# A change to a kernel

A Trainium2 kernel in raw Bass for eight cores. Each change is traced through the code before it is run; then its result is given, and at the end why.

## The inputs

From the reference program:

~~~python
kernel_name = 'mk_seq_postln_d1_jaxref_1024_58aef8'
def setup_inputs(seed: int = 0):
    np.random.seed(seed)
    _w = jnp.asarray
    def _L0_attn_setup():
        import jax, jax.numpy as jnp
        import numpy as np
        B, S, D, H = (2, 2048, 1024, 16)
        HD = D // H
        def _rope_cos_sin(seq_len, head_dim, base=10000.0):
            i = jnp.arange(head_dim // 2, dtype=jnp.float32)
            theta = base ** (-2.0 * i / head_dim)
            m = jnp.arange(seq_len, dtype=jnp.float32)
            ang = jnp.outer(m, theta)
            return (jnp.cos(ang), jnp.sin(ang))
        def _apply_rope(x, cos, sin):
            xr = x[..., 0::2]
            xi = x[..., 1::2]
            c = cos[None, :, None, :]
            s = sin[None, :, None, :]
            out_r = xr * c - xi * s
            out_i = xr * s + xi * c
            return jnp.stack([out_r, out_i], axis=-1).reshape(x.shape)
        key = jax.random.key(seed)
        ks = jax.random.split(key, 7)
        sc = 1.0 / np.sqrt(D)
        return {'x': jax.random.normal(ks[0], (B, S, D), dtype=jnp.float32), 'wq_w': jax.random.normal(ks[1], (D, D), dtype=jnp.float32) * sc, 'wq_b': jax.random.normal(ks[2], (D,), dtype=jnp.float32) * 0.01, 'wk_w': jax.random.normal(ks[3], (D, D), dtype=jnp.float32) * sc, 'wk_b': jax.random.normal(ks[4], (D,), dtype=jnp.float32) * 0.01, 'wv_w': jax.random.normal(ks[5], (D, D), dtype=jnp.float32) * sc, 'wv_b': jax.random.normal(ks[6], (D,), dtype=jnp.float32) * 0.01}
    _L0_attn_in = _L0_attn_setup()
    def _L0_ffn_setup():
        import jax, jax.numpy as jnp
        import numpy as np
        FP8_MAX = 448.0
        SCALE = 1.0
        _FP8_DTYPE = getattr(jnp, 'float8_e4m3fn', jnp.float16)
        def quantize_e4m3(t, scale):
            return jnp.clip(t / scale, -FP8_MAX, FP8_MAX).astype(_FP8_DTYPE)
        key = jax.random.key(seed)
        kx, kw = jax.random.split(key)
        B, N, C, F = (8, 4096, 1024, 1024)
        x = jax.random.normal(kx, (B, N, C), dtype=jnp.float32)
        weight = jax.random.normal(kw, (F, C), dtype=jnp.float32) * 0.02
        bias = jnp.zeros((F,), dtype=jnp.float32)
        return {'x': x, 'weight': weight, 'bias': bias}
    _L0_ffn_in = _L0_ffn_setup()
    _d = {
        "L0_attn_x": _L0_attn_in["x"],
        "L0_attn_wq_w": _L0_attn_in["wq_w"],
        "L0_attn_wq_b": _L0_attn_in["wq_b"],
        "L0_attn_wk_w": _L0_attn_in["wk_w"],
        "L0_attn_wk_b": _L0_attn_in["wk_b"],
        "L0_attn_wv_w": _L0_attn_in["wv_w"],
        "L0_attn_wv_b": _L0_attn_in["wv_b"],
        "L0_ffn_weight": _L0_ffn_in["weight"],
        "L0_ffn_bias": _L0_ffn_in["bias"],
    }
    _x0 = _d["L0_attn_x"]
    _d["L0_attn_x"] = jax.random.normal(jax.random.fold_in(jax.random.key(seed), 1), (8, 2048, 1024), dtype=_x0.dtype)
    del _x0
    return _d
~~~

## The kernel

This version passes the check below. Parts that the changes do not touch are left out, as marked.

~~~python
import numpy as np
import ml_dtypes
import concourse.bass as bass
import concourse.mybir as mybir
from concourse.bass_utils import run_bass_kernel_spmd
from contextlib import ExitStack
F32 = mybir.dt.float32
BF16 = mybir.dt.bfloat16
F8 = mybir.dt.float8e4
AF = mybir.ActivationFunctionType
ALU = mybir.AluOpType
B, S, D, H, HD = 8, 2048, 1024, 16, 64
NT = S // 128
NC = D // 128
NP = H // 2
SHIFT = -8.0
EPS = 1e-5
SWAP = [k ^ 1 for k in range(32)]
NB = 32
NSTEP = NB * NT
SPLIT = 28
def block_of(b):
    if b < 16:
        return b // 8, (b % 8) // 2, b % 2
    if b < SPLIT:
        return 2 + b % 4 // 2, (b - 16) // 4, b % 2
    return 2 + b % 2, 3, (b - SPLIT) // 2
def q_block(p, c):
    return 8 * (p // 2) + 2 * c + p % 2 if p < 4 else 16 + 4 * c + p - 4
JOBS = []
JIDX = {}
FILL = {}
JEND = {}
MMS = {"K": 8, "Q": 8, "V": 16, "T": 4, "F": 8}
def place(job, n0, n1):
    j = len(JOBS)
    JOBS.append(job)
    JIDX[job] = j
    total = MMS[job[0]]
    lo = 0
    for n in range(n0, n1):
        hi = total * (n - n0 + 1) // (n1 - n0)
        if hi > lo:
            FILL.setdefault(n, []).append((j, lo, hi))
            lo = hi
    JEND[j] = n1 - 1
def place_run(jobs, n0, n1):
    ticks = 8 * len(jobs)
    t = 0
    for n in range(n0, n1):
        end = ticks * (n - n0 + 1) // (n1 - n0)
        while t < end:
            job, lo = jobs[t // 8], t % 8
            hi = min(8, lo + end - t)
            w = MMS[job[0]] // 8
            if lo == 0:
                JIDX[job] = len(JOBS)
                JOBS.append(job)
            j = JIDX[job]
            FILL.setdefault(n, []).append((j, lo * w, hi * w))
            t += hi - lo
            if hi == 8:
                JEND[j] = n
for _lo in range(0, 8, 2):
    for _job in (("K", 0, 0), ("Q", 0, 0)):
        if _lo == 0:
            JIDX[_job] = len(JOBS)
            JOBS.append(_job)
            JEND[JIDX[_job]] = -1
        FILL.setdefault(-1, []).append((JIDX[_job], _lo, _lo + 2))
for _n, _jobs in ((0, [("V", 0, 0), ("V", 0, 1)]), (1, [("K", 1, 0)]),
                  (2, [("Q", 1, 0), ("K", 0, 1)]), (3, [("V", 0, 2), ("V", 0, 3)]), (4, [("K", 1, 1)]),
                  (5, [("Q", 0, 1)]), (6, [("K", 0, 2)]), (7, [("V", 0, 4), ("V", 0, 5)]), (8, [("K", 1, 2)]),
                  (9, [("Q", 1, 1)]), (10, [("K", 0, 3)]), (11, [("V", 0, 6), ("V", 0, 7)]), (12, [("K", 1, 3)])):
    for _job in _jobs:
        place(_job, _n, _n + 1)
FIRST = len(JOBS)
_run = [("Q", _p, _c) for _c in (2, 3) for _p in (0, 1)]
for _g in (1, 2):
    _run += [("K", 2 * _g, _c) for _c in range(4)] + [("Q", 2 * _g, 0)] + [("V", _g, _i) for _i in range(8)]
    _run += [("K", 2 * _g + 1, _c) for _c in range(4)] + [("Q", 2 * _g + 1, 0)]
    if _g == 1:
        _run += [("Q", _p, _c) for _c in range(1, 4) for _p in (2, 3)]
place_run(_run, 13, 256)
_run = [("K", 6, _c) for _c in range(4)] + [("Q", 6, 0)] + [("V", 3, _i) for _i in range(8)]
_run += [("K", 7, _c) for _c in range(4)] + [("Q", 7, 0)]
place_run(_run, 256, 304)
place_run([("Q", _p, 1) for _p in range(4, 8)], 304, 332)
GROUPS = []
BN1, YQ, Y1, BN2, OUT, RS1, RS2 = {}, {}, {}, {}, {}, {}, {}
def at(table, n, what):
    table.setdefault(n, []).append(what)
def layernorm1(tiles, bn, rs, y):
    GROUPS.append(tuple(tiles))
    at(RS1, rs, len(GROUPS) - 1)
    for k, t in enumerate(tiles):
        at(BN1, min(bn + k, 514), t)
        at(Y1, min(y + k, 517), t)
def transpose(t, n):
    place(("T", t, 0), n, n + 1)
    place(("T", t, 1), n, n + 1)
def second(t, bn, rs, out):
    at(BN2, bn, t)
    at(RS2, rs, t)
    at(OUT, out, t)
for _t, _n in ((0, 322), (2, 330), (4, 386), (6, 396), (8, 450), (10, 458), (12, 482)):
    layernorm1((_t, _t + 1), _n, _n + 4, _n + 5)
def tile(t, n, a, b):
    for half in range(2):
        place(("T", t + 1, half), n, n + a)
        place(("F", t, half), n + a, n + a + b)
        n += a + b
place(("T", 0, 0), 333, 335)
# ... lines 114 to 132 left out
tile(12, 506, 1, 2)
place(("F", 13, 0), 512, 513)
place(("F", 13, 1), 515, 516)
for _t in range(12):
    _n = JEND[JIDX["F", _t, 1]]
    second(_t, _n + 1, _n + 4, _n + 5)
second(12, 512, 514, 515)
second(13, 517, 518, 519)
TAIL = 14
layernorm1((14, 15), 514, 515, 517)
for _t in (14, 15):
    at(YQ, 516, _t)
    transpose(_t, 518)
for _k, _t in enumerate((14, 15)):
    for _c2 in range(2):
        place(("F", _t, _c2), 519 + _k, 520 + _k)
    second(_t, 519 + _k, 520 + _k, 521 + _k)
NEND = 527
EVAC = {}
for _j in range(len(JOBS)):
    at(EVAC, JEND[_j], _j)
GROUP_OF = {t: gi for gi, ts in enumerate(GROUPS) for t in ts}
def on_act(j):
    kind = JOBS[j][0]
    return (j < FIRST and kind in "KQ" and j != 1) or (kind == "T" and JOBS[j][1] >= TAIL and JOBS[j][2] == 1)
def in_scores(j):
    return JOBS[j][0] == "T" and JOBS[j][1] >= TAIL
BANK, BEFORE = {}, {}
# ... lines 161 to 164 left out
DVE_EVACS = np.cumsum([0 if on_act(j) else 1 for j in range(len(JOBS))]).tolist()
ACT_EVACS = np.cumsum([1 if on_act(j) else 0 for j in range(len(JOBS))]).tolist()
UNITS = [j for j, job in enumerate(JOBS) if job[0] in "KQ"]
UNIT = {JOBS[j]: u for u, j in enumerate(UNITS)}
PV_AT = {}
for _n in range(NSTEP + 2):
# ... lines 171 to 175 left out
NORM_AT = {16 * (b + 1) + 1: b for b in range(NB)}
NRM_READ, NRM_DONE = [], []
for _b in range(NB):
    _base = NRM_DONE[-1] if _b else 0
    NRM_READ.append(_base + (3 if _b >= SPLIT else 2))
    NRM_DONE.append(NRM_READ[-1] + 1)
NQ = 16
QUANT_AT = {60 + 12 * q: q for q in range(NQ)}
def needs(t):
    return 19 + 4 * (t // 4) if t < 12 else 29 + 2 * ((t - 12) // 2)
def build_nc():
    nc = bass.Bass("TRN2", target_bir_lowering=False)
    def hin(name, shape, dt=F32):
        return nc.dram_tensor(name, list(shape), dt, kind="ExternalInput").ap()
    x_h = hin("x", (4, 128, 4, D))
    xt_h = hin("xTc", (4, 128, NC, 512))
# ... lines 192 to 198 left out
    bf_h = hin("bfrep", (128, D))
    tab_h = hin("tab", (128, 4, 2, 512), BF16)
    eyb_h = hin("eyebf", (128, 128), BF16)
    out_h = nc.dram_tensor("out", [S, D], F32, kind="ExternalOutput").ap()
    base = 16512
    top = [base]
    def sb(name, shape, dt=F32, offset=None):
        size = int(np.prod(shape[1:])) * {F32: 4, BF16: 2, F8: 1}[dt]
        if offset is None:
            offset = top[0]
            top[0] += (size + 31) // 32 * 32
        return nc.alloc_sbuf_tensor_at(name, list(shape), dt, offset=offset)
    eyebf = sb("eyebf_s", (128, 128), BF16)
# ... lines 212 to 215 left out
    bn = sb("bn", (128, 8, 12))
    mv = sb("mv", (128, 8, 2))
    lnv = sb("lnv", (128, 8))
    rstd = sb("rstd", (128, 8))
    nmr = sb("nmr", (128, 8))
    xr = sb("xr", (128, NT, D))
    xT_at = top[0]
    xT = sb("xT", (128, 4, NC, 512), BF16)
    kT = sb("kT", (128, 2, 2, S), BF16)
    qT = sb("qT", (128, 8, 512), BF16)
    va = sb("va", (128, 2, NT, 260), BF16)
    tab = sb("tab_s", (128, 4, 2, 512), BF16)
    PT = sb("PT", (128, 4, 1024), BF16)
    wk = sb("wk", (128, 2, NC, 128), BF16)
    wq = sb("wq", (128, 4, NC, 128), BF16)
    wv_at = top[0]
    wv = sb("wv", (128, NC, 256), BF16)
    wfq = sb("wfq", (128, NC, D), BF16)
    bv_s = sb("bv_s", (128, D))
    wst_at = top[0]
    wst = sb("wst", (128, 2, 512))
    w16 = sb("w16", (128, 512))
    w8 = sb("w8", (128, 3, 512), F8)
    wd = sb("wd", (128, 512), BF16)
    on_s = sb("on_s", (128, 512))
    raw = sb("raw", (128, 2, 512), BF16)
    t1 = sb("t1", (128, 2, 512), BF16)
    t2 = sb("t2", (128, 2, 512), BF16)
    t3 = sb("t3", (128, 2, 512), BF16)
    assert top[0] <= 229344, top[0]
    zf = sb("zf", (128, 4, D), offset=xT_at)
    bf_s = sb("bf_s", (128, D), offset=wv_at)
    yqT = sb("yqT", (128, 2, NC, 128), BF16, offset=wst_at)
    yq8 = sb("yq8", (128, 2, D), F8, offset=wst_at + 4096)
    with ExitStack() as ctx:
        ps_sc = ctx.enter_context(nc.psum_tensor("ps_sc", [128, 2, 1024], F32))
        ps_pv = ctx.enter_context(nc.psum_tensor("ps_pv", [128, 2, 512], F32))
        ps_j = ctx.enter_context(nc.psum_tensor("ps_j", [128, 2, 512], F32))
        def sem(name):
            return ctx.enter_context(nc.semaphore(name))
        ld_bias, ld_eye, ld_bf, ld_wv, ld_bvr = map(sem, ("ld_bias", "ld_eye", "ld_bf", "ld_wv", "ld_bvr"))
        ld_bv0 = sem("ld_bv0")
        ld_tab = [sem("ld_tab%d" % c) for c in range(4)]
        ld_wk = [sem("ld_wk%d" % c) for c in range(2)]
        ld_wq = [sem("ld_wq%d" % c) for c in range(4)]
        ld_x0 = [sem("ld_x0_%d" % k) for k in range(4)]
        ld_x = [sem("ld_x%d" % c) for c in range(4)]
        ld_xr = [sem("ld_xr%d" % c) for c in range(4)]
        ld_wf = [sem("ld_wf%d" % c) for c in range(2)]
        ones_ok, eye8_ok, warm_ok = map(sem, ("ones_ok", "eye8_ok", "warm_ok"))
        job_mm, dve_out, act_out = map(sem, ("job_mm", "dve_out", "act_out"))
        rope = sem("rope")
        sc_done, exp_done, pv_done, nrm = map(sem, ("sc_done", "exp_done", "pv_done", "nrm"))
        wq_dve = sem("wq_dve")
        bn1, rs1, y_ok, yq_pool, yq_dve, ybf = map(sem, ("bn1", "rs1", "y_ok", "yq_pool", "yq_dve", "ybf"))
        bn2, rs2, nm_ok, o_act = map(sem, ("bn2", "rs2", "nm_ok", "o_act"))
        st_out = [sem("st_out%d" % c) for c in range(4)]
        block = ctx.enter_context(nc.Block())
        def bank_of(j):
            if in_scores(j):
                _, t, half = JOBS[j]
                return ps_sc.ap()[:, t - TAIL, half * 512:half * 512 + 512]
            return ps_j.ap()[:, BANK[j], :]
        def evicted(e, j):
            if on_act(j):
                e.wait_ge(act_out, ACT_EVACS[j])
            else:
                e.wait_ge(dve_out, DVE_EVACS[j])
        def bank_free(e, j):
            if in_scores(j):
                e.wait_ge(exp_done, NSTEP)
            elif BEFORE[j] is not None:
                evicted(e, BEFORE[j])
        def yq_ready(e, i):
            if i < TAIL:
                e.wait_ge(yq_pool, i + 1)
            else:
                e.wait_ge(yq_dve, i - TAIL + 1)
        @block.sync
        def _(e):
            e.dma_start(out=bk_s[:], in_=bk_h).then_inc(ld_bias, 16)
            e.dma_start(out=bq_s[:], in_=bq_h).then_inc(ld_bias, 16)
            e.wait_ge(ld_x0[0], 16)
            e.dma_start(out=tab[:, 0], in_=tab_h[:, 0]).then_inc(ld_tab[0], 16)
            e.wait_ge(ld_x0[3], 16)
            e.dma_start(out=bv_s[:, 0:256], in_=bv_h[:, 0:256]).then_inc(ld_bv0, 16)
            e.wait_ge(ld_wq[1], 16)
            e.dma_start(out=tab[:, 1], in_=tab_h[:, 1]).then_inc(ld_tab[1], 16)
            e.wait_ge(ld_x[1], 16)
            e.dma_start(out=tab[:, 2], in_=tab_h[:, 2]).then_inc(ld_tab[2], 16)
            e.wait_ge(ld_x[2], 16)
            e.dma_start(out=tab[:, 3], in_=tab_h[:, 3]).then_inc(ld_tab[3], 16)
            e.wait_ge(ld_x[3], 16)
            e.dma_start(out=bv_s[:, 256:1024], in_=bv_h[:, 256:1024]).then_inc(ld_bvr, 16)
            e.dma_start(out=eyebf[:], in_=eyb_h).then_inc(ld_eye, 16)
            def load_wf(q):
                if q >= 2:
                    e.wait_ge(wq_dve, 6 * (q - 2) + 4)
                e.dma_start(out=wst[:, q % 2, :], in_=wf_h[q]).then_inc(ld_wf[q % 2], 16)
            e.wait_ge(sc_done, 40)
            load_wf(0)
            load_wf(1)
            for q in range(2, NQ):
                load_wf(q)
            e.wait_ge(job_mm, JIDX["V", 3, 7] + 1)
            e.dma_start(out=bf_s[:], in_=bf_h).then_inc(ld_bf, 16)
            for i in range(NT):
                e.wait_ge(o_act, i + 1)
                e.dma_start(out=out_h[i * 128:(i + 1) * 128, :], in_=zf[:, i % 4, :]).then_inc(st_out[i % 4], 16)
            for c in range(4):
                e.wait_ge(st_out[c], 64)
        @block.gpsimd
        def _(e):
            e.dma_start(out=wk[:, 0], in_=wk_h[0]).then_inc(ld_wk[0], 16)
            e.dma_start(out=xT[:, 0, 0:2], in_=xt_h[0, :, 0:2]).then_inc(ld_x0[0], 16)
            e.dma_start(out=wq[:, 0], in_=wq_h[0]).then_inc(ld_wq[0], 16)
            for k in range(1, 4):
                e.dma_start(out=xT[:, 0, 2 * k:2 * k + 2], in_=xt_h[0, :, 2 * k:2 * k + 2]).then_inc(ld_x0[k], 16)
            e.dma_start(out=wv[:], in_=wv_h[0]).then_inc(ld_wv, 16)
            e.dma_start(out=wk[:, 1], in_=wk_h[1]).then_inc(ld_wk[1], 16)
            e.dma_start(out=wq[:, 1], in_=wq_h[1]).then_inc(ld_wq[1], 16)
            e.memset(va.ap().rearrange("p b t (h d) -> p (b t h) d", d=65)[:, :, 64:65], 1.0).then_inc(ones_ok, 1)
            for c in range(1, 4):
                e.dma_start(out=xT[:, c], in_=xt_h[c]).then_inc(ld_x[c], 16)
            for c in range(4):
                e.dma_start(out=xr[:, 4 * c:4 * c + 4, :], in_=x_h[c]).then_inc(ld_xr[c], 16)
            def load_k(p):
                e.wait_ge(job_mm, JIDX["K", p - 2, 3] + 1)
                e.dma_start(out=wk[:, p % 2], in_=wk_h[p]).then_inc(ld_wk[p % 2], 16)
            def load_q(p):
                if p >= 4:
                    e.wait_ge(job_mm, JIDX["Q", p - 4, 3] + 1)
                e.dma_start(out=wq[:, p % 4], in_=wq_h[p]).then_inc(ld_wq[p % 4], 16)
            for g in range(1, 4):
                load_k(2 * g)
                e.wait_ge(job_mm, JIDX["V", g - 1, 7] + 1)
                e.dma_start(out=wv[:], in_=wv_h[g]).then_inc(ld_wv, 16)
                load_k(2 * g + 1)
                load_q(2 * g)
                load_q(2 * g + 1)
            e.wait_ge(wq_dve, 6 * NQ)
            for gi, ts in enumerate(GROUPS):
                for i in ts:
                    e.wait_ge(y_ok, i + 1 if i < TAIL else NT)
                    if i < TAIL:
                        if i >= 2:
                            e.wait_ge(job_mm, JIDX["T", i - 2, 1] + 1)
                        e.tensor_copy(yq8[:, i % 2, :], xr[:, i, :], saturate=False).then_inc(yq_pool, 1)
                if gi == 0:
                    e.wait_ge(ld_bf, 16)
                for i in ts:
                    if i < TAIL:
                        e.wait_ge(yq_pool, i + 1)
                    e.tensor_add(xr[:, i, :], xr[:, i, :], bf_s[:]).then_inc(ybf, 1)
        @block.tensor
        def _(e):
            e.wait_ge(ones_ok, 1)
            def job_part(j, lo, hi):
# ... lines 374 to 378 left out
                if kind in "KQ":
                    _, p, c = job
                    w = wk[:, p % 2] if kind == "K" else wq[:, p % 4]
                    if lo == 0:
                        if kind == "K":
                            e.wait_ge(ld_wk[p % 2], 16 * (p // 2 + 1))
                        else:
                            e.wait_ge(ld_wq[p % 4], 16 * (p // 4 + 1))
                        if c:
                            e.wait_ge(ld_x[c], 16)
                    for cc in range(lo, hi):
                        if j == 0 and cc % 2 == 0:
                            e.wait_ge(ld_x0[cc // 2], 16)
                        i = e.matmul(ps, w[:, cc, :], xT[:, c, cc, :],
                                     start=(cc == 0), stop=(cc == NC - 1))
                elif kind == "V":
                    _, g, v = job
# ... lines 396 to 399 left out
                    for m in range(lo, hi):
                        st, cc = 2 * v + m // 8, m % 8
                        i = e.matmul(ps[:, (m // 8) * 256:(m // 8 + 1) * 256],
                                     xT[:, st // 4, cc, (st % 4) * 128:(st % 4 + 1) * 128], wv[:, cc, :],
                                     start=(m == 0), stop=(m == 15), skip_group_check=True)
                elif kind == "T":
                    _, t, half = job
                    if lo == 0:
                        yq_ready(e, t)
                        e.wait_ge(eye8_ok, 1)
                    for m in range(lo, hi):
                        ct = 4 * half + m
                        i = e.matmul(ps[:, m * 128:(m + 1) * 128], yq8[:, t % 2, ct * 128:(ct + 1) * 128],
                                     eye8[:], start=True, stop=True)
                else:
                    _, t, c2 = job
                    if lo == 0:
                        evicted(e, JIDX["T", t, 0])
                        evicted(e, JIDX["T", t, 1])
                        e.wait_ge(wq_dve, 6 * NQ)
                    for cc in range(lo, hi):
                        i = e.matmul(ps, yqT[:, t % 2, cc, :], wfq[:, cc, c2 * 512:(c2 + 1) * 512],
                                     start=(cc == 0), stop=(cc == NC - 1))
                if hi == total:
                    i.then_inc(job_mm, 1)
            def scores(n):
                b, kt = n // NT, n % NT
                g, qc, hp = block_of(b)
                if n >= 2:
                    e.wait_ge(exp_done, n - 1)
                if b < SPLIT:
                    if kt == 0:
                        e.wait_ge(rope, 4 * (UNIT["Q", 2 * g + hp, qc] + 1))
                    if kt % 4 == 0 and qc == 0:
                        e.wait_ge(rope, 4 * (UNIT["K", 2 * g + hp, kt // 4] + 1))
                    for half in range(2):
                        r0 = half * 64
                        i = e.matmul(ps_sc[:, n % 2, half * 512:(half + 1) * 512],
                                     kT[r0:r0 + 64, g % 2, hp, kt * 128:(kt + 1) * 128],
                                     qT[r0:r0 + 64, q_block(2 * g + hp, qc) % 8, :],
                                     start=True, stop=True, tile_position=(r0, 0))
                else:
                    q0 = 256 * hp
                    if kt == 0:
                        e.wait_ge(rope, 4 * (UNIT["Q", 2 * g, qc] + 1))
                        e.wait_ge(rope, 4 * (UNIT["Q", 2 * g + 1, qc] + 1))
                    for m in range(4):
                        pr, half = m // 2, m % 2
                        r0 = half * 64
                        i = e.matmul(ps_sc[:, n % 2, half * 512 + pr * 256:half * 512 + pr * 256 + 256],
                                     kT[r0:r0 + 64, g % 2, pr, kt * 128:(kt + 1) * 128],
                                     qT[r0:r0 + 64, q_block(2 * g + pr, qc) % 8, q0:q0 + 256],
                                     start=True, stop=True, tile_position=(r0, 0))
                i.then_inc(sc_done, 1)
            def pv(n):
                b, kt = n // NT, n % NT
# ... lines 456 to 478 left out
        def _(e):
            def rstd_of(mv_sem, mv_count, s0, k, rs_sem, rs_count):
                e.wait_ge(mv_sem, mv_count)
                e.activation(lnv[:, s0:s0 + k], mv[:, s0:s0 + k, 1], AF.Ln, bias=EPS, scale=1.0).then_inc(rs_sem, 1)
                e.wait_ge(rs_sem, rs_count + 1)
                e.activation(rstd[:, s0:s0 + k], lnv[:, s0:s0 + k], AF.Exp, bias=0.0, scale=-0.5).then_inc(rs_sem, 1)
            e.wait_ge(warm_ok, 1)
            e.activation(lnv[:, 0:1], lnv[:, 0:1], AF.Exp, bias=0.0, scale=1.0)
            for n in range(-1, NEND):
                if 0 <= n < NSTEP:
                    e.wait_ge(sc_done, n + 1)
                    if n >= 4:
                        e.wait_ge(pv_done, n - 3)
                    e.activation(PT[:, n % 4, :], ps_sc[:, n % 2, :], AF.Exp,
                                 bias=SHIFT, scale=0.125).then_inc(exp_done, 1)
                for j in EVAC.get(n, ()):
                    if on_act(j):
                        e.wait_ge(job_mm, j + 1)
                        if JOBS[j][0] == "T":
                            _, t, half = JOBS[j]
                            e.wait_ge(job_mm, JIDX["F", t - 2, 1] + 1)
                            e.activation(yqT.ap()[:, t % 2, 4 * half:4 * half + 4, :],
                                         bank_of(j).rearrange("p (c t) -> p c t", t=128),
                                         AF.Copy, bias=0.0, scale=1.0).then_inc(act_out, 1)
                        else:
                            kind, p, c = JOBS[j]
                            u = UNIT[JOBS[j]]
                            if u == 0:
                                e.wait_ge(ld_bias, 32)
                            if u >= 2:
                                e.wait_ge(rope, 4 * (u - 2) + 2)
                            bias_s = bk_s if kind == "K" else bq_s
                            e.activation(raw[:, u % 2, :], bank_of(j), AF.Identity,
                                         bias=bias_s[:, p:p + 1], scale=1.0).then_inc(act_out, 1)
                for gi in RS1.get(n, ()):
                    ts = GROUPS[gi]
                    rstd_of(bn1, 3 * (ts[-1] + 1), ts[0] % 4, len(ts), rs1, 2 * gi)
                for t in RS2.get(n, ()):
                    rstd_of(bn2, 3 * (t + 1), 4 + t % 4, 1, rs2, 2 * t)
                for i in OUT.get(n, ()):
                    s = 4 + i % 4
                    e.wait_ge(nm_ok, i + 1)
                    e.activation(zf[:, i % 4, :], zf[:, i % 4, :], AF.Identity,
                                 bias=nmr[:, s:s + 1], scale=rstd[:, s:s + 1]).then_inc(o_act, 1)
        @block.vector
        def _(e):
            e.memset(lnv[:, 0:1], 0.0).then_inc(warm_ok, 1)
            def evac(j):
                job = JOBS[j]
                kind = job[0]
                ps = bank_of(j)
                e.wait_ge(job_mm, j + 1)
                if kind in "KQ":
                    _, p, c = job
                    u = UNIT[job]
                    if u == 1:
                        e.wait_ge(ld_bias, 32)
                    else:
                        e.wait_ge(rope, 4 * (u - 2) + 2)
                    bias_s = bk_s if kind == "K" else bq_s
                    e.tensor_scalar_add(raw[:, u % 2, :], ps, bias_s[:, p:p + 1]).then_inc(dve_out, 1)
                elif kind == "V":
                    _, g, v = job
                    if g == 0:
                        e.wait_ge(ld_bv0, 16)
                    else:
                        e.wait_ge(ld_bvr, 16)
                    if g >= 2:
                        e.wait_ge(pv_done, 128 * (g - 1))
                    e.wait_ge(ones_ok, 1)
                    dst = va.ap()[:, g % 2, 2 * v:2 * v + 2, :].rearrange("p t (h d) -> p t h d", d=65)[:, :, :, 0:64]
                    bv = bv_s.ap()[:, g * 256:(g + 1) * 256].rearrange("p (o h d) -> p o h d", o=1, d=64)
                    e.tensor_add(dst, ps.rearrange("p (t h d) -> p t h d", t=2, d=64),
                                 bv.to_broadcast([128, 2, 4, 64])).then_inc(dve_out, 1)
                elif kind == "T":
                    _, t, half = job
                    if t >= 2:
                        e.wait_ge(job_mm, JIDX["F", t - 2, 1] + 1)
                    elif t == 0:
                        e.wait_ge(wq_dve, 6 * NQ)
                    e.tensor_copy(yqT.ap()[:, t % 2, 4 * half:4 * half + 4, :],
                                  ps.rearrange("p (c t) -> p c t", t=128)).then_inc(dve_out, 1)
                else:
                    _, t, c2 = job
                    e.wait_ge(ybf, t + 1)
                    if t >= 4:
                        e.wait_ge(st_out[t % 4], 16 * (t // 4))
                    e.tensor_add(zf[:, t % 4, c2 * 512:(c2 + 1) * 512], ps,
                                 xr[:, t, c2 * 512:(c2 + 1) * 512]).then_inc(dve_out, 1)
            def rope_unit(u):
                kind, p, c = JOBS[UNITS[u]]
                g = p // 2
                evicted(e, UNITS[u])
                e.wait_ge(ld_tab[c], 16)
                if u >= 2:
                    e.wait_ge(rope, 4 * (u - 1))
                e.tensor_mul(t1[:, u % 2, :], raw[:, u % 2, :], tab[:, c, 0, :]).then_inc(rope, 1)
                e.tensor_mul(t2[:, u % 2, :], raw[:, u % 2, :], tab[:, c, 1, :]).then_inc(rope, 1)
                e.wait_ge(rope, 4 * u + 2)
                e.stream_shuffle(t3.ap()[:, u % 2, :].bitcast(F32), t2.ap()[:, u % 2, :].bitcast(F32),
                                 mask=SWAP).then_inc(rope, 1)
                e.wait_ge(rope, 4 * u + 3)
                if kind == "K":
                    if g >= 2:
                        e.wait_ge(sc_done, 128 * (g - 1))
                    dst = kT[:, g % 2, p % 2, c * 512:(c + 1) * 512]
                else:
                    if g >= 1:
                        e.wait_ge(sc_done, 16 * (q_block(p, c) - 7))
                    dst = qT[:, q_block(p, c) % 8, :]
                e.tensor_add(dst, t1[:, u % 2, :],
                             t3[:, u % 2, :]).then_inc(rope, 1)
            def norm(b):
                g, qc, hp = block_of(b)
                k = NRM_DONE[b - 1] if b else 0
                rc = rc_s.ap().rearrange("p (h t one) -> p h t one", h=2, one=1)
                acc = ps_pv.ap()[:, :, 0:260].rearrange("p h (t d) -> p h t d", d=65)
                e.wait_ge(pv_done, (b + 1) * NT)
                if b:
                    e.wait_ge(nrm, k)
                e.reciprocal(rc, acc[:, :, :, 64:65]).then_inc(nrm, 1)
                e.wait_ge(nrm, k + 1)
                if b < SPLIT:
                    on = on_s.ap().rearrange("p (h t d) -> p h t d", h=2, t=4)
                    e.tensor_mul(on, acc[:, :, :, 0:64], rc.to_broadcast([128, 2, 4, 64])).then_inc(nrm, 1)
                    e.wait_ge(nrm, k + 2)
                    e.wait_ge(ld_xr[qc], 16)
                    c0 = (4 * g + 2 * hp) * 64
                    xsl = xr.ap()[:, qc * 4:qc * 4 + 4, c0:c0 + 128].rearrange("p t (h d) -> p h t d", h=2)
                    e.tensor_add(xsl, xsl, on).then_inc(nrm, 1)
                else:
                    on = on_s.ap().rearrange("p (q r h d) -> p h r q d", q=2, r=2, h=2)
                    for h in range(2):
                        e.tensor_mul(on[:, h], acc[:, h, :, 0:64].rearrange("p (r q) d -> p r q d", r=2),
                                     rc[:, h].rearrange("p (r q) one -> p r q one", r=2).to_broadcast(
                                         [128, 2, 2, 64])).then_inc(nrm, 1)
                    e.wait_ge(nrm, k + 3)
                    t0 = 12 + 2 * hp
                    xsl = xr[:, t0:t0 + 2, g * 256:(g + 1) * 256]
                    e.tensor_add(xsl, xsl, on_s.ap().rearrange("p (q c) -> p q c", q=2)).then_inc(nrm, 1)
            def quant(q):
                w = wst[:, q % 2, :]
                k = 6 * q
                e.wait_ge(ld_wf[q % 2], 16 * (q // 2 + 1))
                if q:
                    e.wait_ge(wq_dve, k)
                e.tensor_scalar(w16[:], w, 0.0625, 28.0, ALU.mult, ALU.min).then_inc(wq_dve, 1)
                e.tensor_scalar(w8[:, 0, :], w, 1.0, -1.0, ALU.min, ALU.max, saturate=False).then_inc(wq_dve, 1)
                e.wait_ge(wq_dve, k + 1)
                e.tensor_scalar(w8[:, 1, :], w16[:], -28.0, 1.0, ALU.max, ALU.mult,
                                saturate=False).then_inc(wq_dve, 1)
                e.tensor_scalar(w8[:, 2, :], w16[:], 0.0625, -0.0625, ALU.min, ALU.max,
                                saturate=False).then_inc(wq_dve, 1)
                e.wait_ge(wq_dve, k + 4)
                e.tensor_sub(wd[:], w8[:, 1, :], w8[:, 2, :]).then_inc(wq_dve, 1)
                e.wait_ge(wq_dve, k + 5)
                e.scalar_tensor_tensor(wfq[:, q // 2, (q % 2) * 512:(q % 2 + 1) * 512], wd[:], 16.0, w8[:, 0, :],
                                       ALU.mult, ALU.add).then_inc(wq_dve, 1)
            def bn_tile(src, slot, done, count):
                e.bn_stats(bn[:, slot, 0:6], src[:, 0:512]).then_inc(done, 1)
                e.bn_stats(bn[:, slot, 6:12], src[:, 512:1024]).then_inc(done, 1)
                e.wait_ge(done, count + 2)
                e.bn_aggr(mv[:, slot, :], bn[:, slot, :]).then_inc(done, 1)
            def first_norm(i):
                s = i % 4
                e.wait_ge(rs1, 2 * (GROUP_OF[i] + 1))
                if i >= TAIL:
                    e.wait_ge(yq_dve, i - TAIL + 1)
                e.tensor_scalar(xr[:, i, :], xr[:, i, :], mv[:, s, 0:1], rstd[:, s:s + 1],
                                ALU.subtract, ALU.mult).then_inc(y_ok, 1)
            def last_fp8(i):
                s = i % 4
                e.wait_ge(rs1, 2 * (GROUP_OF[i] + 1))
                e.wait_ge(job_mm, JIDX["T", i - 2, 1] + 1)
                e.tensor_scalar(yq8[:, i % 2, :], xr[:, i, :], mv[:, s, 0:1], rstd[:, s:s + 1],
                                ALU.subtract, ALU.mult, saturate=False).then_inc(yq_dve, 1)
            for n in range(-1, NEND):
                for j in EVAC.get(n, ()):
                    if not on_act(j):
                        evac(j)
                    if j in UNITS and n not in NORM_AT:
                        rope_unit(UNITS.index(j))
                if n in NORM_AT:
                    norm(NORM_AT[n])
                    for j in EVAC.get(n, ()):
                        if j in UNITS:
                            rope_unit(UNITS.index(j))
                if n == 50:
                    e.wait_ge(ld_eye, 16)
                    e.tensor_copy(eye8[:], eyebf[:], saturate=False).then_inc(eye8_ok, 1)
                if n in QUANT_AT:
                    quant(QUANT_AT[n])
                for i in BN1.get(n, ()):
                    e.wait_ge(nrm, NRM_DONE[needs(i)])
                    if i >= 4:
                        e.wait_ge(y_ok, i - 3)
                    bn_tile(xr[:, i, :], i % 4, bn1, 3 * i)
                for i in YQ.get(n, ()):
                    last_fp8(i)
                for i in Y1.get(n, ()):
                    first_norm(i)
                for i in BN2.get(n, ()):
                    evicted(e, JIDX["F", i, 1])
                    if i >= 4:
                        e.wait_ge(o_act, i - 3)
                    bn_tile(zf[:, i % 4, :], 4 + i % 4, bn2, 3 * i)
                for i in OUT.get(n, ()):
                    s = 4 + i % 4
                    e.wait_ge(rs2, 2 * (i + 1))
                    e.scalar_tensor_tensor(nmr[:, s:s + 1], mv[:, s, 0:1], -1.0, rstd[:, s:s + 1],
                                           ALU.mult, ALU.mult).then_inc(nm_ok, 1)
    return nc
def _host_prep(L0_attn_wq_w, L0_attn_wq_b, L0_attn_wk_w, L0_attn_wk_b,
               L0_attn_wv_w, L0_attn_wv_b, L0_ffn_weight, L0_ffn_bias):
    def columns(w, width):
        a = np.asarray(w).T.reshape(NC, 128, D // width, width)
        return np.ascontiguousarray(a.transpose(2, 1, 0, 3))
# ... lines 696 to 712 left out
    tab = np.ascontiguousarray(np.stack([cos, sin], axis=2).astype(ml_dtypes.bfloat16))
    eyebf = np.eye(128, dtype=ml_dtypes.bfloat16)
# ... lines 715 to 732 left out
~~~

## The check

Each version is built for the chip and then run in the instruction-level simulator with its race detector on. The run must end, and the outputs must be finite and agree with the reference within bounds. A version can fail by a data race, a semaphore race, a deadlock, NaN or inf, wrong values, a read of memory that it has not written, or a refusal by the build. The simulator fills memory that was never written with NaN and refuses most reads of bytes that still belong to an earlier tile.

## Change 1, to the kernel above

~~~diff
--- before.py
+++ after.py
@@ -31,7 +31,7 @@
 JIDX = {}
 FILL = {}
 JEND = {}
-MMS = {"K": 8, "Q": 8, "V": 16, "T": 4, "F": 8}
+MMS = {"K": 8, "Q": 8, "V": 16, "T": 4, "F": 9}
 def place(job, n0, n1):
     j = len(JOBS)
     JOBS.append(job)
@@ -61,13 +61,8 @@
             t += hi - lo
             if hi == 8:
                 JEND[j] = n
-for _lo in range(0, 8, 2):
-    for _job in (("K", 0, 0), ("Q", 0, 0)):
-        if _lo == 0:
-            JIDX[_job] = len(JOBS)
-            JOBS.append(_job)
-            JEND[JIDX[_job]] = -1
-        FILL.setdefault(-1, []).append((JIDX[_job], _lo, _lo + 2))
+place(("K", 0, 0), -1, 0)
+place(("Q", 0, 0), -1, 0)
 for _n, _jobs in ((0, [("V", 0, 0), ("V", 0, 1)]), (1, [("K", 1, 0)]),
                   (2, [("Q", 1, 0), ("K", 0, 1)]), (3, [("V", 0, 2), ("V", 0, 3)]), (4, [("K", 1, 1)]),
                   (5, [("Q", 0, 1)]), (6, [("K", 0, 2)]), (7, [("V", 0, 4), ("V", 0, 5)]), (8, [("K", 1, 2)]),
@@ -84,18 +79,19 @@
 place_run(_run, 13, 256)
 _run = [("K", 6, _c) for _c in range(4)] + [("Q", 6, 0)] + [("V", 3, _i) for _i in range(8)]
 _run += [("K", 7, _c) for _c in range(4)] + [("Q", 7, 0)]
-place_run(_run, 256, 304)
-place_run([("Q", _p, 1) for _p in range(4, 8)], 304, 332)
+place_run(_run, 256, 300)
+place_run([("Q", _p, 1) for _p in range(4, 8)], 300, 330)
 GROUPS = []
 BN1, YQ, Y1, BN2, OUT, RS1, RS2 = {}, {}, {}, {}, {}, {}, {}
 def at(table, n, what):
     table.setdefault(n, []).append(what)
-def layernorm1(tiles, bn, rs, y):
+def layernorm1(tiles, bn, rs, yq):
     GROUPS.append(tuple(tiles))
     at(RS1, rs, len(GROUPS) - 1)
     for k, t in enumerate(tiles):
-        at(BN1, min(bn + k, 514), t)
-        at(Y1, min(y + k, 517), t)
+        at(BN1, bn[k], t)
+        at(YQ, yq[k], t)
+        at(Y1, yq[k] + 1, t)
 def transpose(t, n):
     place(("T", t, 0), n, n + 1)
     place(("T", t, 1), n, n + 1)
@@ -103,8 +99,13 @@
     at(BN2, bn, t)
     at(RS2, rs, t)
     at(OUT, out, t)
-for _t, _n in ((0, 322), (2, 330), (4, 386), (6, 396), (8, 450), (10, 458), (12, 482)):
-    layernorm1((_t, _t + 1), _n, _n + 4, _n + 5)
+layernorm1((0, 1), (322, 323), 328, (329, 330))
+layernorm1((2, 3), (330, 331), 336, (340, 348))
+layernorm1((4, 5), (386, 387), 392, (393, 394))
+layernorm1((6, 7), (402, 403), 408, (412, 426))
+layernorm1((8, 9), (450, 451), 455, (456, 457))
+layernorm1((10, 11), (460, 461), 468, (474, 484))
+layernorm1((12, 13), (483, 484), 489, (491, 498))
 def tile(t, n, a, b):
     for half in range(2):
         place(("T", t + 1, half), n, n + a)
@@ -135,13 +136,12 @@
 place(("F", 13, 1), 515, 516)
 for _t in range(12):
     _n = JEND[JIDX["F", _t, 1]]
-    second(_t, _n + 1, _n + 4, _n + 5)
+    second(_t, _n + 1, _n + 5, _n + 7)
 second(12, 512, 514, 515)
 second(13, 517, 518, 519)
 TAIL = 14
-layernorm1((14, 15), 514, 515, 517)
+layernorm1((14, 15), (514, 514), 515, (516, 516))
 for _t in (14, 15):
-    at(YQ, 516, _t)
     transpose(_t, 518)
 for _k, _t in enumerate((14, 15)):
     for _c2 in range(2):
@@ -180,7 +180,7 @@
     NRM_READ.append(_base + (3 if _b >= SPLIT else 2))
     NRM_DONE.append(NRM_READ[-1] + 1)
 NQ = 16
-QUANT_AT = {60 + 12 * q: q for q in range(NQ)}
+QUANT_AT = {68 + 16 * (q // 2) + 6 * (q % 2): q for q in range(NQ)}
 def needs(t):
     return 19 + 4 * (t // 4) if t < 12 else 29 + 2 * ((t - 12) // 2)
 def build_nc():
@@ -228,7 +228,6 @@
     PT = sb("PT", (128, 4, 1024), BF16)
     wk = sb("wk", (128, 2, NC, 128), BF16)
     wq = sb("wq", (128, 4, NC, 128), BF16)
-    wv_at = top[0]
     wv = sb("wv", (128, NC, 256), BF16)
     wfq = sb("wfq", (128, NC, D), BF16)
     bv_s = sb("bv_s", (128, D))
@@ -238,13 +237,15 @@
     w8 = sb("w8", (128, 3, 512), F8)
     wd = sb("wd", (128, 512), BF16)
     on_s = sb("on_s", (128, 512))
+    sel = sb("sel", (128, 128), BF16)
+    bf3 = sb("bf3", (128, D), BF16)
+    one3 = sb("one3", (128, 3))
     raw = sb("raw", (128, 2, 512), BF16)
-    t1 = sb("t1", (128, 2, 512), BF16)
-    t2 = sb("t2", (128, 2, 512), BF16)
-    t3 = sb("t3", (128, 2, 512), BF16)
+    t1 = sb("t1", (128, 512), BF16)
+    t2 = sb("t2", (128, 512), BF16)
+    t3 = sb("t3", (128, 512), BF16)
     assert top[0] <= 229344, top[0]
     zf = sb("zf", (128, 4, D), offset=xT_at)
-    bf_s = sb("bf_s", (128, D), offset=wv_at)
     yqT = sb("yqT", (128, 2, NC, 128), BF16, offset=wst_at)
     yq8 = sb("yq8", (128, 2, D), F8, offset=wst_at + 4096)
     with ExitStack() as ctx:
@@ -253,12 +254,13 @@
         ps_j = ctx.enter_context(nc.psum_tensor("ps_j", [128, 2, 512], F32))
         def sem(name):
             return ctx.enter_context(nc.semaphore(name))
+        bias3 = sem("bias3")
         ld_bias, ld_eye, ld_bf, ld_wv, ld_bvr = map(sem, ("ld_bias", "ld_eye", "ld_bf", "ld_wv", "ld_bvr"))
         ld_bv0 = sem("ld_bv0")
         ld_tab = [sem("ld_tab%d" % c) for c in range(4)]
         ld_wk = [sem("ld_wk%d" % c) for c in range(2)]
         ld_wq = [sem("ld_wq%d" % c) for c in range(4)]
-        ld_x0 = [sem("ld_x0_%d" % k) for k in range(4)]
+        ld_x0 = [sem("ld_x0_%d" % k) for k in range(2)]
         ld_x = [sem("ld_x%d" % c) for c in range(4)]
         ld_xr = [sem("ld_xr%d" % c) for c in range(4)]
         ld_wf = [sem("ld_wf%d" % c) for c in range(2)]
@@ -267,7 +269,7 @@
         rope = sem("rope")
         sc_done, exp_done, pv_done, nrm = map(sem, ("sc_done", "exp_done", "pv_done", "nrm"))
         wq_dve = sem("wq_dve")
-        bn1, rs1, y_ok, yq_pool, yq_dve, ybf = map(sem, ("bn1", "rs1", "y_ok", "yq_pool", "yq_dve", "ybf"))
+        bn1, rs1, y_ok, yq_ok = map(sem, ("bn1", "rs1", "y_ok", "yq_ok"))
         bn2, rs2, nm_ok, o_act = map(sem, ("bn2", "rs2", "nm_ok", "o_act"))
         st_out = [sem("st_out%d" % c) for c in range(4)]
         block = ctx.enter_context(nc.Block())
@@ -286,18 +288,13 @@
                 e.wait_ge(exp_done, NSTEP)
             elif BEFORE[j] is not None:
                 evicted(e, BEFORE[j])
-        def yq_ready(e, i):
-            if i < TAIL:
-                e.wait_ge(yq_pool, i + 1)
-            else:
-                e.wait_ge(yq_dve, i - TAIL + 1)
         @block.sync
         def _(e):
             e.dma_start(out=bk_s[:], in_=bk_h).then_inc(ld_bias, 16)
             e.dma_start(out=bq_s[:], in_=bq_h).then_inc(ld_bias, 16)
-            e.wait_ge(ld_x0[0], 16)
+            e.wait_ge(ld_wk[0], 16)
             e.dma_start(out=tab[:, 0], in_=tab_h[:, 0]).then_inc(ld_tab[0], 16)
-            e.wait_ge(ld_x0[3], 16)
+            e.wait_ge(ld_wq[0], 16)
             e.dma_start(out=bv_s[:, 0:256], in_=bv_h[:, 0:256]).then_inc(ld_bv0, 16)
             e.wait_ge(ld_wq[1], 16)
             e.dma_start(out=tab[:, 1], in_=tab_h[:, 1]).then_inc(ld_tab[1], 16)
@@ -312,13 +309,12 @@
                 if q >= 2:
                     e.wait_ge(wq_dve, 6 * (q - 2) + 4)
                 e.dma_start(out=wst[:, q % 2, :], in_=wf_h[q]).then_inc(ld_wf[q % 2], 16)
-            e.wait_ge(sc_done, 40)
+            e.dma_start(out=wst.ap().rearrange("p a b -> p (a b)"), in_=bf_h).then_inc(ld_bf, 16)
+            e.wait_ge(bias3, 19)
             load_wf(0)
             load_wf(1)
             for q in range(2, NQ):
                 load_wf(q)
-            e.wait_ge(job_mm, JIDX["V", 3, 7] + 1)
-            e.dma_start(out=bf_s[:], in_=bf_h).then_inc(ld_bf, 16)
             for i in range(NT):
                 e.wait_ge(o_act, i + 1)
                 e.dma_start(out=out_h[i * 128:(i + 1) * 128, :], in_=zf[:, i % 4, :]).then_inc(st_out[i % 4], 16)
@@ -327,10 +323,9 @@
         @block.gpsimd
         def _(e):
             e.dma_start(out=wk[:, 0], in_=wk_h[0]).then_inc(ld_wk[0], 16)
-            e.dma_start(out=xT[:, 0, 0:2], in_=xt_h[0, :, 0:2]).then_inc(ld_x0[0], 16)
+            for k in range(2):
+                e.dma_start(out=xT[:, 0, 4 * k:4 * k + 4], in_=xt_h[0, :, 4 * k:4 * k + 4]).then_inc(ld_x0[k], 16)
             e.dma_start(out=wq[:, 0], in_=wq_h[0]).then_inc(ld_wq[0], 16)
-            for k in range(1, 4):
-                e.dma_start(out=xT[:, 0, 2 * k:2 * k + 2], in_=xt_h[0, :, 2 * k:2 * k + 2]).then_inc(ld_x0[k], 16)
             e.dma_start(out=wv[:], in_=wv_h[0]).then_inc(ld_wv, 16)
             e.dma_start(out=wk[:, 1], in_=wk_h[1]).then_inc(ld_wk[1], 16)
             e.dma_start(out=wq[:, 1], in_=wq_h[1]).then_inc(ld_wq[1], 16)
@@ -353,20 +348,6 @@
                 load_k(2 * g + 1)
                 load_q(2 * g)
                 load_q(2 * g + 1)
-            e.wait_ge(wq_dve, 6 * NQ)
-            for gi, ts in enumerate(GROUPS):
-                for i in ts:
-                    e.wait_ge(y_ok, i + 1 if i < TAIL else NT)
-                    if i < TAIL:
-                        if i >= 2:
-                            e.wait_ge(job_mm, JIDX["T", i - 2, 1] + 1)
-                        e.tensor_copy(yq8[:, i % 2, :], xr[:, i, :], saturate=False).then_inc(yq_pool, 1)
-                if gi == 0:
-                    e.wait_ge(ld_bf, 16)
-                for i in ts:
-                    if i < TAIL:
-                        e.wait_ge(yq_pool, i + 1)
-                    e.tensor_add(xr[:, i, :], xr[:, i, :], bf_s[:]).then_inc(ybf, 1)
         @block.tensor
         def _(e):
             e.wait_ge(ones_ok, 1)
@@ -387,8 +368,8 @@
                         if c:
                             e.wait_ge(ld_x[c], 16)
                     for cc in range(lo, hi):
-                        if j == 0 and cc % 2 == 0:
-                            e.wait_ge(ld_x0[cc // 2], 16)
+                        if j == 0 and cc % 4 == 0:
+                            e.wait_ge(ld_x0[cc // 4], 16)
                         i = e.matmul(ps, w[:, cc, :], xT[:, c, cc, :],
                                      start=(cc == 0), stop=(cc == NC - 1))
                 elif kind == "V":
@@ -405,7 +386,7 @@
                 elif kind == "T":
                     _, t, half = job
                     if lo == 0:
-                        yq_ready(e, t)
+                        e.wait_ge(yq_ok, t + 1)
                         e.wait_ge(eye8_ok, 1)
                     for m in range(lo, hi):
                         ct = 4 * half + m
@@ -417,9 +398,13 @@
                         evicted(e, JIDX["T", t, 0])
                         evicted(e, JIDX["T", t, 1])
                         e.wait_ge(wq_dve, 6 * NQ)
-                    for cc in range(lo, hi):
-                        i = e.matmul(ps, yqT[:, t % 2, cc, :], wfq[:, cc, c2 * 512:(c2 + 1) * 512],
-                                     start=(cc == 0), stop=(cc == NC - 1))
+                        e.wait_ge(bias3, 19)
+                    for m in range(lo, hi):
+                        if m == 0:
+                            i = e.matmul(ps, sel[:], bf3[:, c2 * 512:(c2 + 1) * 512], start=True, stop=False)
+                        else:
+                            i = e.matmul(ps, yqT[:, t % 2, m - 1, :], wfq[:, m - 1, c2 * 512:(c2 + 1) * 512],
+                                         start=False, stop=(m == NC))
                 if hi == total:
                     i.then_inc(job_mm, 1)
             def scores(n):
@@ -560,7 +545,7 @@
                                   ps.rearrange("p (c t) -> p c t", t=128)).then_inc(dve_out, 1)
                 else:
                     _, t, c2 = job
-                    e.wait_ge(ybf, t + 1)
+                    e.wait_ge(y_ok, t + 1)
                     if t >= 4:
                         e.wait_ge(st_out[t % 4], 16 * (t // 4))
                     e.tensor_add(zf[:, t % 4, c2 * 512:(c2 + 1) * 512], ps,
@@ -570,12 +555,12 @@
                 g = p // 2
                 evicted(e, UNITS[u])
                 e.wait_ge(ld_tab[c], 16)
-                if u >= 2:
-                    e.wait_ge(rope, 4 * (u - 1))
-                e.tensor_mul(t1[:, u % 2, :], raw[:, u % 2, :], tab[:, c, 0, :]).then_inc(rope, 1)
-                e.tensor_mul(t2[:, u % 2, :], raw[:, u % 2, :], tab[:, c, 1, :]).then_inc(rope, 1)
+                if u >= 1:
+                    e.wait_ge(rope, 4 * u)
+                e.tensor_mul(t1[:], raw[:, u % 2, :], tab[:, c, 0, :]).then_inc(rope, 1)
+                e.tensor_mul(t2[:], raw[:, u % 2, :], tab[:, c, 1, :]).then_inc(rope, 1)
                 e.wait_ge(rope, 4 * u + 2)
-                e.stream_shuffle(t3.ap()[:, u % 2, :].bitcast(F32), t2.ap()[:, u % 2, :].bitcast(F32),
+                e.stream_shuffle(t3.ap().bitcast(F32), t2.ap().bitcast(F32),
                                  mask=SWAP).then_inc(rope, 1)
                 e.wait_ge(rope, 4 * u + 3)
                 if kind == "K":
@@ -586,8 +571,8 @@
                     if g >= 1:
                         e.wait_ge(sc_done, 16 * (q_block(p, c) - 7))
                     dst = qT[:, q_block(p, c) % 8, :]
-                e.tensor_add(dst, t1[:, u % 2, :],
-                             t3[:, u % 2, :]).then_inc(rope, 1)
+                e.tensor_add(dst, t1[:],
+                             t3[:]).then_inc(rope, 1)
             def norm(b):
                 g, qc, hp = block_of(b)
                 k = NRM_DONE[b - 1] if b else 0
@@ -639,33 +624,58 @@
                 e.bn_stats(bn[:, slot, 6:12], src[:, 512:1024]).then_inc(done, 1)
                 e.wait_ge(done, count + 2)
                 e.bn_aggr(mv[:, slot, :], bn[:, slot, :]).then_inc(done, 1)
+            def fp8(i):
+                s = i % 4
+                e.wait_ge(rs1, 2 * (GROUP_OF[i] + 1))
+                if i >= 2:
+                    e.wait_ge(job_mm, JIDX["T", i - 2, 1] + 1)
+                else:
+                    e.wait_ge(wq_dve, 6 * NQ)
+                e.tensor_scalar(yq8[:, i % 2, :], xr[:, i, :], mv[:, s, 0:1], rstd[:, s:s + 1],
+                                ALU.subtract, ALU.mult, saturate=False).then_inc(yq_ok, 1)
             def first_norm(i):
                 s = i % 4
-                e.wait_ge(rs1, 2 * (GROUP_OF[i] + 1))
-                if i >= TAIL:
-                    e.wait_ge(yq_dve, i - TAIL + 1)
+                e.wait_ge(yq_ok, i + 1)
                 e.tensor_scalar(xr[:, i, :], xr[:, i, :], mv[:, s, 0:1], rstd[:, s:s + 1],
                                 ALU.subtract, ALU.mult).then_inc(y_ok, 1)
-            def last_fp8(i):
-                s = i % 4
-                e.wait_ge(rs1, 2 * (GROUP_OF[i] + 1))
-                e.wait_ge(job_mm, JIDX["T", i - 2, 1] + 1)
-                e.tensor_scalar(yq8[:, i % 2, :], xr[:, i, :], mv[:, s, 0:1], rstd[:, s:s + 1],
-                                ALU.subtract, ALU.mult, saturate=False).then_inc(yq_dve, 1)
+            def split_bias(h):
+                b, left, part, to = wst[:, h, :], w16[:], wd[:], bf3[:, h * 512:(h + 1) * 512]
+                k = 3 + 8 * h
+                e.wait_ge(bias3, k)
+                e.tensor_copy(part, b).then_inc(bias3, 1)
+                e.wait_ge(bias3, k + 1)
+                e.tensor_scalar(to, part, one3[:, 0:1], None, ALU.mult).then_inc(bias3, 1)
+                e.tensor_sub(left, b, part).then_inc(bias3, 1)
+                for r in (1, 2):
+                    e.wait_ge(bias3, k + 3 * r)
+                    e.tensor_copy(part, left).then_inc(bias3, 1)
+                    e.wait_ge(bias3, k + 3 * r + 1)
+                    e.scalar_tensor_tensor(to, part, one3[:, r:r + 1], to, ALU.mult, ALU.add).then_inc(bias3, 1)
+                    if r == 1:
+                        e.tensor_sub(left, left, part).then_inc(bias3, 1)
+            late = []
             for n in range(-1, NEND):
                 for j in EVAC.get(n, ()):
                     if not on_act(j):
                         evac(j)
-                    if j in UNITS and n not in NORM_AT:
-                        rope_unit(UNITS.index(j))
+                    if j in UNITS:
+                        late.append(UNITS.index(j))
                 if n in NORM_AT:
                     norm(NORM_AT[n])
-                    for j in EVAC.get(n, ()):
-                        if j in UNITS:
-                            rope_unit(UNITS.index(j))
-                if n == 50:
+                if n < 16 or n >= NSTEP or n % 16 not in (15, 0):
+                    for u in late:
+                        rope_unit(u)
+                    late = []
+                if n == 38:
                     e.wait_ge(ld_eye, 16)
                     e.tensor_copy(eye8[:], eyebf[:], saturate=False).then_inc(eye8_ok, 1)
+                    e.tensor_copy(one3[:, 0:3], eyebf[:, 0:3]).then_inc(bias3, 1)
+                    e.memset(sel[:], 0.0).then_inc(bias3, 1)
+                    e.wait_ge(bias3, 2)
+                    e.memset(sel[0:3, :], 1.0).then_inc(bias3, 1)
+                    e.wait_ge(ld_bf, 16)
+                if n in (42, 55):
+                    split_bias(n // 55)
                 if n in QUANT_AT:
                     quant(QUANT_AT[n])
                 for i in BN1.get(n, ()):
@@ -674,7 +684,7 @@
                         e.wait_ge(y_ok, i - 3)
                     bn_tile(xr[:, i, :], i % 4, bn1, 3 * i)
                 for i in YQ.get(n, ()):
-                    last_fp8(i)
+                    fp8(i)
                 for i in Y1.get(n, ()):
                     first_norm(i)
                 for i in BN2.get(n, ()):
~~~

### Trace

1. The diff, hunk by hunk.
   - `MMS["F"]` goes 8→9.
   - The first K and Q jobs stop interleaving and become two `place` calls at n=-1.
   - The `place_run` ranges become 256–300 and 300–330.
   - `layernorm1` takes explicit ticks and fills `YQ` for every tile. The `second` offsets become +5 and +7.
   - `QUANT_AT` moves.
   - SBUF: `sel`, `bf3`, `one3` arrive, `t1`/`t2`/`t3` are halved, `bf_s` goes.
   - Semaphores: `bias3` and `yq_ok` arrive; `yq_pool`, `yq_dve`, `ybf` go; `ld_x0` has two entries.
   - Sync loads `bf_h` into `wst`. The GpSimd normalisation tail is removed.
   - PE: F gains a bias matmul.
   - DVE: `fp8` for all tiles, `split_bias`, and deferred ropes through `late`.

2. First jobs. `FILL[-1]` is [(0,0,8),(1,0,8)]. Job 0 waits `ld_x0[0]` at cc=0 and `ld_x0[1]` at cc=4. Job 1 reads the same `xT` chunk later on the PE queue, so job 0's waits cover it. `JEND` is -1 for both, and job numbers follow issue order, which `job_mm` needs. Sync now waits for `ld_wk[0]` and `ld_wq[0]` at 16. Could a second load meet those waits instead? `load_k(2)` waits on `job_mm` from K(0,3), and those matmuls follow the first load, so the first +16 always comes first.

3. Space. Added: 256 + 2048 + 32 = 2336 bytes. Removed: 3 × 1024 = 3072. The top falls by 736, so the assertion keeps holding.

4. Bias count. At n=38 `bias3` gets one3 → 1 and sel → 2; after `wait_ge(bias3, 2)` the partial memset makes 3. In `split_bias(0)`, k=3: copy 4, scalar 5, sub 6; r=1 waits 6, copy 7, waits 7, stt 8, sub 9; r=2 waits 9, copy 10, waits 10, stt 11. That equals k+8. The second call has k=11 and ends at 19, matching sync's and PE's `wait_ge(bias3, 19)`. `n // 55` gives 0 for 42 and 1 for 55. Each rewrite of `part` waits for the previous reads of it, so the DVE read-after-write hazard in the Trainium skill's VectorE page is covered by these waits.

5. Bias values. `one3` is the first three columns of the identity: row r holds 1 in column r. So `bf3` row 0 gets the high part, row 1 the middle, row 2 the low, and other rows zero. `sel` has ones in rows 0–2 and zeros elsewhere; the matmul gives high+middle+low for every token. All 128 partitions of both operands are written. The operands are bf16 in SBUF and the output is fp32 in one bank. `start=True` is now on m=0 only and the eight data matmuls accumulate with `start=False`; by the skill's PSUM page that first matmul clears the bank's bits. Indices m-1 run 0..7, and `stop` falls on m=8. `job_part`'s computation of `total` is left out; `place` uses `MMS`.

6. Buffers shared with the bias. `wst` receives `bf_h` with nothing earlier there; DVE waits `ld_bf` at n=38 before its reads at 42 and 55. `load_wf(0)` overwrites `wst` only after `bias3` is 19. `quant(0)` at n=68 waits `ld_wf[0]`, which lies behind 19, so `w16` and `wd` are free as well. Does sync hang? It waits for DVE tick 55, and DVE's wait on `ld_bf` is served by a DMA issued earlier in sync's queue. No cycle. Quant ticks run 68, 74, 84, ..., 180, 186, all distinct and in q order.

7. `yq8` and `yqT`. `yqT` is 4096 bytes exactly over `wst`; `yq8` is 2048 bytes over `w16`. `fp8(0)` and `fp8(1)` wait `wq_dve` ≥ 96, so quant's uses are over. Later ones wait for T(i-2,1). PE waits `yq_ok` t+1. `first_norm` waits `yq_ok` i+1 before overwriting `xr`, so the fp8 read is complete. F's evacuation waits `y_ok` t+1 in place of `ybf`; the bias no longer enters `xr`, only PSUM.

8. Normalisation ticks. BN1(0) at 322 needs block 19, normalised at 321. BN1(4) at 386 needs 385; 450 needs 449; 483 needs 481; 514 needs 513. Slot reuse waits `y_ok` i-3: BN1(8) at 450 needs Y1(4) at 394, BN1(11) at 461 needs Y1(7) at 427, BN1(15) at 514 needs Y1(11) at 485. Every RS1 tick follows its BN1 ticks and precedes its YQ: 323 < 328 < 329, 403 < 408 < 412, 484 < 489 < 491, 514 < 515 < 516. The tail keeps the order 516, 517, 518.

9. Does `fp8(i)` wait for a T job that comes later, or T's evacuation come before YQ? T(0,0) occupies 333–335 after YQ(0) at 329. At the other end T(13,0) is at 506 after YQ(13) at 498. The placements between them are in the left-out lines, which the diff does not touch. This point cannot be closed from the printed lines alone; the YQ spacing (340, 348, 412, 426, 474, 484) looks fitted to them.

10. Deferred ropes. A unit ending at tick 15 or 0 mod 16 waits until after `norm` at tick 1. Two dangers: a third evacuation before the flush (it waits `rope` 4(u-2)+2 on the same queue), and scores needing the held unit before `norm`'s `pv_done` can arrive. The run 13–256 has 46 jobs, about 5.28 ticks each, with ends at 12 + ceil(5.2826k). Held ends include 160 (Q(3,3), needed at 240), 176 (K(4,2), needed at 256), 240 (K(5,1), needed at 272) and 255 (Q(5,0), flushed at 257, needed at 272). None is needed at the adjoining boundary.

11. The run 256–300 has 18 jobs, about 2.44 ticks each: K(6,·) end 258, 260, 263, 265; Q(6,0) 268; V(3,·) 270–287; K(7,·) 290, 292, 295, 297; Q(7,0) 299. Block 18 starts at 288 and block 19 at 304, all later. Q(·,1) end 307, 314, 322, 329, for needs at 320, 336, 352, 368. At most two ends fall within three ticks, so no third evacuation blocks. The overwrite of `kT` by K(6) waits `sc_done` 256, already reached at tick 258. Ticks below 16 flush each time, and so do ticks from 512 on, so no unit is lost.

12. Single `t1`–`t3`. `rope_unit(u)` waits `rope` ≥ 4u, the previous unit's final add, before rewriting them; then 4u+2 and 4u+3 as before. The raw-slot count 4(u-2)+2 still means both multiplications have read. At n=-1 the order becomes evac(1), rope(0), rope(1); evac u=1 waits only `ld_bias`. No cycle.

13. `second`. Offsets +5 and +7 keep BN2 < RS2 < OUT. OUT on ACT waits `nm_ok` from the same DVE tick, which waits `rs2` from two ticks before. F(11,1) ends by about 505, giving RS2 near 510 and OUT near 512, ahead of tile 12's 514 and 515. BN2(13) at 517 needs only OUT(9).

14. Weighing. No printed line yields a race, a missing write or a wrong sum. The riskiest new access is `fp8` writing `yq8` over `w16`, closed by `e.wait_ge(wq_dve, 6 * NQ)` and the T(i-2,1) wait. The remaining risk is a tick cycle through the left-out tile and Q placements, and the builder's handling of `tensor_scalar` with `None`. The forecast is that the version passes.

Verdict before the run: it passes the check (chance of passing: 82 in 100).

### Result

The version passed the check. It also gave the right result on a Trainium2 chip.

## Why change 1 passed

A near version deadlocked:

~~~text
DeadlockException: Deadlock detected!
simulate(): machine quiescent with 5 timeline(s) still parked — deadlock:
  Core 0: PE waits for DVE, DVE waits for PE.
  Core 0: PE is stuck at I-5095 (EventSemaphore, just before kernel.py:422): rope (Sem135) is 204 and must be >= 208. DVE I-11397 (TensorTensor, kernel.py:560) would add 1, but comes 11 instructions after I-11386, where DVE is stuck; 51 more instructions would add to it.
  Core 0: DVE is stuck at I-11386 (EventSemaphore, just before kernel.py:584): pv_done (Sem138) is 302 and must be >= 304. PE I-5112 (Matmult, kernel.py:450) would add 1, but comes 17 instructions after I-5095, where PE is stuck; 209 more instructions would add to it.
[cut]
~~~

From that version to this one:

~~~diff
--- before.py
+++ after.py
@@ -80,6 +80,6 @@
 _run = [("K", 6, _c) for _c in range(4)] + [("Q", 6, 0)] + [("V", 3, _i) for _i in range(8)]
 _run += [("K", 7, _c) for _c in range(4)] + [("Q", 7, 0)]
-place_run(_run, 256, 304)
-place_run([("Q", _p, 1) for _p in range(4, 8)], 304, 332)
+place_run(_run, 256, 300)
+place_run([("Q", _p, 1) for _p in range(4, 8)], 300, 330)
 GROUPS = []
 BN1, YQ, Y1, BN2, OUT, RS1, RS2 = {}, {}, {}, {}, {}, {}, {}
~~~

The place most easily broken is the deferred `rope_unit`. From tick 16 to tick 510, a unit whose tick is 15 or 0 modulo 16 stays in `late` until the next tick that is 1 modulo 16, after `norm`.

`scores(304)` opens block 19, for which `block_of` gives g=3, qc=0, hp=1, so PE waits `rope` ≥ 4·(UNIT["Q", 7, 0]+1). Fifty-one units precede Q(7,0): 32 K and 19 Q. That makes 208, the message's number.

In the near version `place_run(_run, 256, 304)` puts 18 jobs in 48 ticks, so Q(7,0) ends at 303. Since 303 % 16 is 15, the unit is held until 305. There `norm(18)` runs first and waits `pv_done` ≥ 304. PE had reached 302; the next matmul that would raise `pv_done`, I-5112, comes 17 instructions after I-5095, where PE sits on `rope`, at 204 of 208. Each engine waits for work queued behind the other's wait.

Here `place_run(_run, 256, 300)` ends Q(7,0) at 299. As 299 % 16 is 11, the ropes run in that tick, before `norm(18)`. The units that are held in the printed runs are roped well before they are needed: the tightest, Q(5,0), at 255, is roped at 257 and needed at 272. The Q placements in the left-out lines cannot be checked this way.

The deciding rule comes from the code and the message: a unit needed at a block's first score must not be held over that block boundary.

The trace in hindsight. Steps 10 and 11 decided it: the boundary hazard was named and Q(7,0) placed at 299.

- Step 4: waits that hold a rewrite of `part` behind its readers cover write-after-read. The read-after-write hazard is covered by the waits between each copy and its readers, such as `e.wait_ge(bias3, k + 1)`.
- Step 10 holds as to 256 and 272: `rope` is one count, so the wait for Q(4,0) at 256 already includes K(4,2), whose data is first read at 264, and the wait for Q(5,0) at 272 includes K(5,1), first read at 276.
- Step 12: "evac u=1 waits only `ld_bias`": `e.wait_ge(job_mm, j + 1)` comes first.
- Step 13: "BN2(13) at 517 needs only OUT(9)": it also waits `evicted(e, JIDX["F", i, 1])`.

Step 13's "about 505" is a guess from left-out placements, and step 9 stayed open on them. Step 2 justified `ld_wk[0]`, not `ld_wq[0]`. The run settles step 9's possible cycle and the `None` operand of `tensor_scalar`.

To carry over. When work is deferred past a block boundary on one queue, compute the exact tick of every deferred unit, and check that the first consumer across that boundary does not come ahead of the work the deferring engine waits for.
